# A change to a kernel

A Trainium2 kernel in Tile. Each change is traced through the code before it is run; then its result is given, and at the end why.

## The inputs

From the reference program:

~~~python
kernel_name = 'mk_adj_preln_d4_adj_64_70db6f'
~~~

The reference program's inputs, by name, type and shape:

~~~text
x: float32 [4096, 64]
adj: float32 [4096, 4096]
L0_gnn_intent_embeds: float32 [4096, 32]
L0_gnn_W_sp: float32 [6, 64, 32]
L0_gnn_a_sp: float32 [6, 64]
L0_gnn_W_int: float32 [2, 64, 32]
L0_gnn_a_int: float32 [2, 64]
L0_gnn_W_out: float32 [256, 64]
L0_gnn_a_out: float32 [128]
L1_gnn_r: float32 [1]
L1_gnn_w_att: float32 [128, 1]
L1_gnn_b_att: float32 [1]
L2_gnn_W: float32 [128, 64]
L2_gnn_b: float32 [64]
L3_gnn_weight: float32 [64, 64]
L3_gnn_bias: float32 [64]
~~~

## The kernel

This version passes the check below. Parts that the changes do not touch are left out, as marked.

~~~python
import math
from itertools import zip_longest
from contextlib import ExitStack, contextmanager
import concourse.bass as bass
import concourse.tile as tile
from concourse import bass_isa, mybir
from concourse.masks import make_identity
from concourse._compat import with_exitstack
F32 = mybir.dt.float32
BF16 = mybir.dt.bfloat16
F16 = mybir.dt.float16
F8 = mybir.dt.float8e4
# ... lines 13 to 19 left out
PSUM = bass.MemoryType.PSUM
DRAM = bass.MemoryType.DRAM
RMAX = bass_isa.ReduceOp.max
P = 128
N = 4096
NB = N // P
D = 64
G = 512
NG = N // G
GB = G // P
# ... lines 30 to 34 left out
MIN_NORM = 1e-15
PROJ_EPS = 0.004
CLIP = 1.0 - 1e-7
# ... lines 38 to 54 left out
NS = HW // G
# ... lines 56 to 89 left out
):
# ... lines 91 to 97 left out
    HO = NH * O
    D1 = D + 1
    cpool = ctx.enter_context(tc.tile_pool(name="const", bufs=1))
    npool = ctx.enter_context(tc.tile_pool(name="nodes", bufs=1))
    spool = ctx.enter_context(tc.tile_pool(name="small", bufs=2))
# ... lines 103 to 113 left out
    one_t = const(1.0, "one_t")
# ... lines 115 to 130 left out
    def layernorm_relu():
        with tc.tile_pool(name="ln", bufs=1) as wide:
# ... lines 133 to 142 left out
        nc.scalar.activation(var, var, AF.Sqrt, bias=eps_t, scale=1.0 / D)
# ... lines 144 to 147 left out
        ps = pool.tile([P, G], F32, name="tr", tag="misc")
# ... lines 149 to 152 left out
        ps = pool.tile([P, G], F32, name="row", tag="misc")
# ... lines 154 to 163 left out
        ps = ps_pool.tile([P, GB, width], F32, name="sumsT", tag="misc")
# ... lines 165 to 217 left out
        nc.scalar.activation(dst, t, AF.Exp, scale=1.0 - ALPHA)
    with ExitStack() as l0:
# ... lines 220 to 240 left out
        with ExitStack() as ha:
            hp = ha.enter_context(tc.tile_pool(name="heads", bufs=1))
            work = ha.enter_context(tc.tile_pool(name="hwork", bufs=2))
            ps_acc = ha.enter_context(tc.tile_pool(name="ps_acc", bufs=6, space=PSUM))
# ... lines 245 to 324 left out
            for g in range(NG):
# ... lines 326 to 355 left out
                for b in range(GB):
                    pt = ps.tile([P, NH // 2, P], F32, name="pairsT", tag="misc")
# ... lines 358 to 393 left out
        with ExitStack() as oa:
            hp = oa.enter_context(tc.tile_pool(name="outatt", bufs=1))
            work = oa.enter_context(tc.tile_pool(name="owork", bufs=2))
            ps_acc = oa.enter_context(tc.tile_pool(name="ps_oacc", bufs=2, space=PSUM))
# ... lines 398 to 427 left out
    with ExitStack() as l1:
        lp = l1.enter_context(tc.tile_pool(name="l1", bufs=1))
        wide = l1.enter_context(tc.tile_pool(name="l1wide", bufs=2))
        work = l1.enter_context(tc.tile_pool(name="l1work", bufs=3))
        ps_acc = l1.enter_context(tc.tile_pool(name="ps_vacc", bufs=2, space=PSUM))
        ps_dist = l1.enter_context(tc.tile_pool(name="ps_dist", bufs=2, space=PSUM))
        ps = l1.enter_context(tc.tile_pool(name="ps_l1", bufs=2, space=PSUM))
        KA = D + 2
        def scalar_tile(name):
            return lp.tile([P, 1], F32, name=name)
        rt, rabs, sqc, cc = (scalar_tile(n) for n in ("rt", "rabs", "sqc", "cc"))
# ... lines 439 to 473 left out
        pc = lp.tile([P, NB], F32, name="pc")
        nc.vector.tensor_scalar(pc, a, cneg, 1.0, ALU.mult, ALU.add)
        pm = lp.tile([P, NB], F32, name="pm")
        nc.vector.tensor_scalar(pm, pc, MIN_NORM, None, ALU.max)
        zn = norm_of(a, "zn")
        nc.vector.tensor_scalar(zn, zn, sqc, None, ALU.mult)
        zr = small("zr")
        nc.vector.reciprocal(zr, zn)
        nc.vector.tensor_scalar(zn, zn, CLIP, None, ALU.min)
        la, lb = small("la"), small("lb")
        nc.scalar.activation(la, zn, AF.Ln, bias=one_t, scale=1.0)
# ... lines 485 to 489 left out
        nrb = dot(h, wab[:, 1:2, :].to_broadcast([P, NB, D]), "nrb")
# ... lines 491 to 499 left out
        for dst, scale, fill in (
            (XA, 1.0, lambda t: (nc.vector.memset(t[:, :, D], 1.0),
                                 nc.vector.tensor_copy(t[:, :, D + 1], a))),
            (LDn, m2c, lambda t: (nc.vector.memset(t[:, :, D], 1.0),
                                  nc.vector.tensor_scalar(t[:, :, D + 1], a, c2, None, ALU.mult))),
            (LDs, -2.0, lambda t: (nc.vector.tensor_copy(t[:, :, D], a),
                                   nc.vector.memset(t[:, :, D + 1], 1.0))),
        ):
            aug = wide.tile([P, NB, KA], F32, name="aug", tag="wide")
# ... lines 509 to 616 left out
    with ExitStack() as l2:
        lp = l2.enter_context(tc.tile_pool(name="l2", bufs=1))
        work = l2.enter_context(tc.tile_pool(name="l2work", bufs=2))
        ps_acc = l2.enter_context(tc.tile_pool(name="ps_nacc", bufs=2, space=PSUM))
        ps = l2.enter_context(tc.tile_pool(name="ps_l2", bufs=3, space=PSUM))
# ... lines 622 to 669 left out
    with ExitStack() as l3:
        lp = l3.enter_context(tc.tile_pool(name="l3", bufs=1))
        work = l3.enter_context(tc.tile_pool(name="l3work", bufs=3))
        ps_acc = l3.enter_context(tc.tile_pool(name="ps_sacc", bufs=2, space=PSUM))
        ps = l3.enter_context(tc.tile_pool(name="ps_l3", bufs=2, space=PSUM))
# ... lines 675 to 689 left out
        after = lp.tile([P, P], BF16, name="after")
# ... lines 691 to 707 left out
        for g in range(NG):
            acc = ps_acc.tile([D, G], F32, name="sacc", tag="sacc")
            later = None
            for q in reversed(range(NQ)):
# ... lines 712 to 714 left out
                for t in reversed(range(JT)):
# ... lines 716 to 722 left out
                    if j > 0:
                        now = work.tile([P, G], BF16, name="later", tag="later")
# ... lines 725 to 774 left out
):
# ... lines 776 to 782 left out
    HO = NH * O
# ... lines 784 to 788 left out
    npool = ctx.enter_context(tc.tile_pool(name="nodes", bufs=1))
    spool = ctx.enter_context(tc.tile_pool(name="small", bufs=2))
# ... lines 791 to 804 left out
    one_t = const(1.0, "one_t")
# ... lines 806 to 812 left out
        for bs in halves:
# ... lines 814 to 827 left out
    def in_order():
# ... lines 829 to 832 left out
        last = {}
# ... lines 834 to 865 left out
    def inverse_root(name, v, pool):
        y, t = (pool.tile([P, v.shape[1]], F32, name=n, tag=n) for n in (name, name + "t"))
        nc.vector.tensor_scalar(
            y.bitcast(I32), v.bitcast(I32), -0.5, ROOT_BITS, ALU.mult, ALU.add
        )
        for _ in range(3):
            nc.gpsimd.tensor_tensor(t, y, y, ALU.mult)
            nc.gpsimd.tensor_tensor(t, t, v, ALU.mult)
            nc.gpsimd.tensor_scalar(t, t, -0.5, 1.5, ALU.mult, ALU.add)
            nc.gpsimd.tensor_tensor(y, y, t, ALU.mult)
        return y
    def norm_steps(bs, wide, tag, act=True, beside=(False,)):
        nb = bs.stop - bs.start
        hb = h[:, bs]
        mean = small("ln_mean", NB // 2)[:, 0:nb]
        nc.vector.tensor_reduce(mean, x[:, bs], AX.X, ALU.add)
        yield False
        nc.vector.tensor_scalar(mean, mean, 1.0 / D, None, ALU.mult)
        nc.vector.tensor_tensor(hb, x[:, bs], over(mean, D), ALU.subtract)
        yield False
        sq = wide.tile([P, nb, D], F32, name="ln_sq", tag=tag)
        if act:
            nc.scalar.activation(sq, hb, AF.Square)
        else:
            nc.vector.tensor_tensor(sq, hb, hb, ALU.mult)
        yield act
        var = small("ln_var", NB // 2)[:, 0:nb]
        nc.vector.tensor_reduce(var, sq, AX.X, ALU.add)
        if beside[0]:
            nc.gpsimd.tensor_scalar(var, var, 1.0 / D, LN_EPS, ALU.mult, ALU.add)
            yield True
            var = inverse_root("ln_root", var, wide)
            yield True
            yield True
        else:
            nc.scalar.activation(var, var, AF.Sqrt, bias=eps_t, scale=1.0 / D)
            yield True
            nc.vector.reciprocal(var, var)
        nc.vector.scalar_tensor_tensor(hb, hb, 0.0, over(var, D), ALU.max, ALU.mult)
        yield False
    def layernorm_relu(pool=None, tag="wide"):
        with ExitStack() as ln:
            wide = pool or ln.enter_context(tc.tile_pool(name="ln", bufs=2))
# ... lines 909 to 912 left out
        ps = pool.tile([P, G], F32, name="tr", tag="misc")
# ... lines 914 to 917 left out
        ps = pool.tile([P, G], F32, name="row", tag="misc")
# ... lines 919 to 928 left out
        ps = ps_pool.tile([P, GB, width], F32, name="sumsT", tag="misc")
# ... lines 930 to 942 left out
    with ExitStack() as l0:
# ... lines 944 to 1028 left out
        def transfers_after(src, *pairs):
            ins = nc.gpsimd.tensor_copy(tick.bitcast(src.dtype)[:, 0 : src.shape[1]], src)
# ... lines 1031 to 1156 left out
        with ExitStack() as pa:
            hp = pa.enter_context(tc.tile_pool(name="prep", bufs=1))
# ... lines 1159 to 1165 left out
            pm = ps.tile([P, HO], F32, name="pmh", tag="misc")
# ... lines 1167 to 1195 left out
            rows = spool.tile([P, 1], F32, name="rows")
# ... lines 1197 to 1202 left out
            now = value_tiles()
# ... lines 1204 to 1291 left out
        with ExitStack() as ha:
            hp = ha.enter_context(tc.tile_pool(name="heads", bufs=2))
# ... lines 1294 to 1296 left out
            ps_acc = ha.enter_context(tc.tile_pool(name="ps_acc", bufs=1, space=PSUM))
# ... lines 1298 to 1335 left out
            for hf in range(2):
# ... lines 1337 to 1345 left out
                for hd in range(NH):
                    first = hd == 0
# ... lines 1348 to 1361 left out
                    coming = iter(())
# ... lines 1363 to 1365 left out
                    if hf == 0 and hd + 1 < NH:
# ... lines 1367 to 1369 left out
                        now = value_tiles()
                        coming = value_steps(hd + 1, *now, zt, free[2])
                    elif hf == 0 or hd + 1 < NH:
                        now = value_tiles()
# ... lines 1374 to 1389 left out
                    def add_up(acc, values, moving, start, stop):
                        for k in range(NS):
                            ins = nc.tensor.matmul(
# ... lines 1393 to 1399 left out
                    def empty_rows():
# ... lines 1401 to 1403 left out
                        pf = ps.tile([P, GB, NS, NH], F32, name="pf", tag="misc")
# ... lines 1405 to 1422 left out
                    for j0 in range(0, NB, 2):
# ... lines 1424 to 1446 left out
                        def inside(of_b):
                            for i, j in enumerate(range(j0, j0 + 2)):
                                for n, (acc, y) in enumerate(parts):
                                    if (acc is accB) not in of_b:
                                        continue
                                    ins = add_up(
# ... lines 1453 to 1455 left out
                                        start=j == 0 and (n == 0 or acc is not parts[n - 1][0]),
                                        stop=j == NB - 1
                                        and (acc is not accB or n == len(parts) - 2 - spatial),
                                    )
                            return ins
# ... lines 1461 to 1463 left out
                        elif j0 == 0 and not first:
# ... lines 1465 to 1467 left out
                        for i, j in enumerate(range(j0, j0 + 2)):
                            for c in range(2):
                                cs = slice(c * O, (c + 1) * O)
# ... lines 1471 to 1485 left out
                        if first and j0 == 4:
                            dm = ps.tile([P, G], F32, name="dm", tag="misc")
                        if first and j0 >= 4:
# ... lines 1489 to 1500 left out
                        if first and j0 == NB - 6:
                            assert counted == NB
                            with behind(*done_at):
                                empty_rows()
                        if j0 == 0 and not first:
# ... lines 1506 to 1508 left out
                        if hf == 0 and first and j0 // 2 < NB // 4:
                            with behind(sums, *done_at):
# ... lines 1511 to 1517 stand in the diff
                        if j0 >= 2 and pending:
                            next(pending, None)
# ... lines 1520 to 1541 left out
                    def finish_unit(hf=hf, hd=hd, ev=ev, fme=fme):
# ... lines 1543 to 1547 left out
                        def by_block(s):
                            pt = ps.tile([P, GB, NS, O], F32, name="pt", tag="misc")
                            for b in range(GB):
                                nc.tensor.transpose(
                                    pt[:, b].rearrange("p k o -> p (k o)"),
# ... lines 1553 to 1555 left out
                            return pt
# ... lines 1557 to 1560 left out
                        pt, pt1 = by_block(0), by_block(1)
                        rd2 = work.tile([P, HB], F32, name="rd2", tag="rd2")
                        nc.vector.tensor_reduce(grouped(rd), pt[:, :, :, 0:3], AX.X, ALU.add)
                        nc.vector.tensor_reduce(grouped(rd2), pt[:, :, :, 3:6], AX.X, ALU.add)
# ... lines 1565 to 1568 left out
                        pt = by_block(2)
                        nc.vector.tensor_tensor(rd, rd, wh, ALU.mult)
                        nc.vector.tensor_tensor(rd, rd, rd2, ALU.subtract)
# ... lines 1572 to 1619 left out
                        if final:
                            extremes(1, slice(HB, NB - GB))
                        product(NS - 1)
                    pending = finish_unit()
            for _ in pending:
                pass
            with in_order():
                scores_row(1)
                extremes(2, slice(NB - GB, NB))
# ... lines 1629 to 1632 left out
        lq = ctx.enter_context(tc.tile_pool(name="l1", bufs=1))
        KX = 8
        KA = D + KX
        def scalar_tile(name):
            return lq.tile([P, 1], F32, name=name)
        rt, rabs, sqc, cc = (scalar_tile(n) for n in ("rt", "rabs", "sqc", "cc"))
# ... lines 1639 to 1642 left out
        def radii():
            nc.vector.scalar_tensor_tensor(rabs, rt, -1.0, rt, ALU.mult, ALU.max)
            nc.vector.reciprocal(sqc, rabs)
            nc.vector.tensor_tensor(cc, rt, rt, ALU.mult)
            nc.vector.reciprocal(cc, cc)
            nc.vector.tensor_tensor(c2, cc, cc, ALU.mult)
            nc.vector.tensor_scalar(m2c, cc, -2.0, None, ALU.mult)
            nc.vector.tensor_scalar(s2c, sqc, math.sqrt(2.0) * DIST_S, None, ALU.mult)
# ... lines 1651 to 1654 left out
            nc.vector.tensor_copy(ident16, ident)
# ... lines 1656 to 1662 left out
        a, pc, pm, pinv, pabs, left, nrb = (
            lq.tile([P, NB], F32, name=n) for n in ("a", "pc", "pm", "pinv", "pabs", "left", "nrb")
# ... lines 1665 to 1667 left out
        XC, XH, LC, LH = (
            t.bitcast(F16)[0:rows, i * N : (i + 1) * N]
            for t in (XA_all, LD_all)
            for i, rows in enumerate((P, KA))
        )
        C_XH, C_XL, C_XH2, C_EX, C_XH3, C_EL = 0, D, 2 * D, 3 * D, 3 * D + KX, 4 * D + KX
        ident16 = lq.tile([P, P], F16, name="ident16")
        MOV = lq.tile([P, N], BF16, name="MOV")
# ... lines 1676 to 1682 stand in the diff
            def scal(name):
                return work.tile([P, n], F32, name=name, tag=name, bufs=1)
            t = fat("hh")
            nc.scalar.activation(t, hb, AF.Square)
            ab, pcb, pib, pab = a[:, bs], pc[:, bs], pinv[:, bs], pabs[:, bs]
            nc.vector.tensor_reduce(ab, t, AX.X, ALU.add)
            yield False
# ... lines 1690 to 1715 stand in the diff
            e16 = work.tile([P, n, 2, 2], F16, name="e16", tag="e16", bufs=1)
            en = ef.rearrange("p i b -> p b i")
            nc.vector.tensor_copy(e16[:, :, :, 0], en)
            nc.vector.tensor_tensor(e16[:, :, :, 1], en, e16[:, :, :, 0], ALU.subtract)
# ... lines 1720 to 1739 stand in the diff
                    t, hb, wab[:, i : i + 1, :].to_broadcast([P, n, D]), ALU.mult
                )
                nc.vector.tensor_reduce(dst[:, bs], t, AX.X, ALU.add)
                yield False
            nc.vector.tensor_tensor(la, la, lb, ALU.subtract)
            nc.vector.scalar_tensor_tensor(la, la, 0.5, zr, ALU.mult, ALU.mult)
            nc.vector.tensor_tensor(left[:, bs], left[:, bs], la, ALU.mult)
            nc.vector.tensor_tensor(nrb[:, bs], nrb[:, bs], la, ALU.mult)
            nc.vector.tensor_scalar(nrb[:, bs], nrb[:, bs], bt, -1.0, ALU.add, ALU.mult)
# ... lines 1749 to 1753 left out
        def layer1_sides(bs, bank, aug):
            for b0 in range(bs.start, bs.stop, OB):
                sides = (XC, C_XL, P), (LC, C_XH, P), (XH, C_XH2, KA), (LH, C_XH3, KA)
                for dst, c, cols in sides:
# ... lines 1758 to 1767 stand in the diff
            tmp = lq.tile([P, n], F32, name="ptmp")
            lr_d = dram.tile([3, n * P], BF16, name="lr_d")
            nc.vector.tensor_copy(tmp, left[:, bs])
            for c in range(3):
                nc.vector.tensor_copy(p16[:, c], tmp)
# ... lines 1773 to 1779 stand in the diff
            nc.sync.dma_start(lr_d.rearrange("c (b p) -> (c b) p", b=n), rows)
            for r in range(0, 2 * O, O):
                nc.sync.dma_start(MOV[r : r + 3, bs.start * P : bs.stop * P], lr_d)
        HO2 = N // 4
        NK = HO2 // G
# ... lines 1785 to 1790 stand in the diff
            ps_acc = ob.enter_context(tc.tile_pool(name="ps_oacc", bufs=6, space=PSUM))
            ps = ob.enter_context(tc.tile_pool(name="ps_omisc", bufs=2, space=PSUM))
            vals = who[:, :, 0:D]
# ... lines 1794 to 1800 left out
            YB = hp.tile([P, NB, 2, D], F16, name="YBo")
            YC = hp.tile([P, NB, 2, D], F16, name="YCo")
# ... lines 1803 to 1806 left out
            YCn = hp.tile([P, NB // 8, 2, 2 * D], F16, name="YCn")
            negated = []
            aug = hp.tile([P, NB, C_EL + KX], F16, name="aug")
            meano = hp.tile([P, NK, 2, D], F16, name="meano")
# ... lines 1811 to 1824 left out
            for u in range(4):
                us = slice(u % 2 * HO2, (u % 2 + 1) * HO2)
# ... lines 1827 to 1832 left out
            psv = ps.tile([P, 8, D], F32, name="psv", tag="misc")
# ... lines 1834 to 1916 left out
            def finish_unit(u, evs, between=lambda: None):
# ... lines 1918 to 1960 left out
                for k, nm in enumerate(moved):
                    b0 = u * OB + k * GB
# ... lines 1963 to 1965 left out
            for u in range(4):
# ... lines 1967 to 1973 left out
                for q in range(NQ):
# ... lines 1975 to 1977 left out
                    for t in range(0, JT, 2):
# ... lines 1979 to 1992 left out
                        B2.append(B)
                        if t:
# ... lines 1995 to 2000 left out
                            if u == 1 and j0 == 2:
                                with behind(kept.ins):
                                    nc.gpsimd.memset(MOV, 0.0)
                        products = [(accB, YB[:, j0 : j0 + 2], B), (accC, YC[:, j0 : j0 + 2], C)]
                        if whole:
                            products[1] = accC, YC[:, j0 : j0 + 2], edges.bitcast(F8)
                            yn = YCn[:, j0 // 8].rearrange("p i (s d) -> p i s d", d=D)
                            products.append((accC, yn, B))
                        for acc, Y, E in products:
                            for i in range(2):
                                for k in range(NK):
                                    sums = nc.tensor.matmul(
# ... lines 2013 to 2016 left out
                                        stop=acc is accB and j0 + i == NB - 1,
                                    )
                    with behind(sums.ins):
                        for t in range(JT):
                            j = q * JT + t
                            fl = dict(start=(j == 0), stop=(j == NB - 1))
                            for k in range(NK):
                                ks = slice(k * G, (k + 1) * G)
# ... lines 2025 to 2033 left out
                                    rhs=m[:, t, ks].bitcast(F8),
                                    **fl,
# ... lines 2036 to 2049 stand in the diff
                nc.vector.tensor_copy(evD, dd)
                em = work.tile([P, G], F16, name="emo", tag="emo", bufs=1)
                nc.vector.tensor_scalar(em, evD, 0.0, None, ALU.is_equal)
                evs = [evD]
                for k in range(NK):
                    ev = work.tile([P, G], F32, name="evB", tag="evB", bufs=NK)
                    (nc.vector.tensor_copy if k else nc.scalar.copy)(ev, accB[k])
                    evs.append(ev)
                for k in range(NK):
# ... lines 2059 to 2067 left out
                    evs.append(ev)
                pending = (u, evs)
            side = lambda: ps_acc.tile([P, OB * P], F16, name="trd", tag="acc")
            asked = []
            coming = layer1_sides(slice(0, NB - OB), side, aug)
            def ask(n=1):
                for _ in range(n):
                    asked.extend(s for s in (next(coming, None),) if s)
            def bring(copy):
                copy(*asked.pop(0))
            with in_order():
                ask()
                bring(nc.scalar.copy)
                between = iter((1, 2, 1, 1, 0))
                def beside_unit():
                    n = next(between)
                    ask(n)
                    if n == 2:
                        bring(nc.vector.tensor_copy)
# ... lines 2087 to 2112 stand in the diff
        nc.vector.tensor_reduce(way[:, 0:1], pc, AX.X, ALU.max)
        nc.vector.tensor_reduce(way[:, 1:2], pc, AX.X, ALU.min)
        nc.vector.tensor_scalar(way[:, 1:2], way[:, 1:2], -1.0, None, ALU.mult)
        nc.vector.scalar_tensor_tensor(tmp, pc, -1.0, pc, ALU.mult, ALU.min)
# ... lines 2117 to 2120 left out
        nc.vector.scalar_tensor_tensor(tmp, nrb, -1.0, nrb, ALU.mult, ALU.max)
# ... lines 2122 to 2137 left out
        nc.vector.tensor_scalar(w1, w1, 0.0, None, ALU.is_gt)
        nc.vector.tensor_copy(bad[:, 4 * NB + 2 : 4 * NB + 3], w1)
    def pairs_fast(es, VT, nodes, scales):
# ... lines 2141 to 2147 stand in the diff
        for r in range(0, 2 * O, O):
            nc.gpsimd.memset(one3[r : r + 3, :], 1.0)
# ... lines 2150 to 2157 stand in the diff
        ends, beside, seen = [], [True], set()
        edges, sig, far, accs, squares = {}, {}, {}, {}, {}
        with ExitStack() as ss:
            ps_u = ss.enter_context(tc.tile_pool(name="ps_u", bufs=2, space=PSUM))
            ps_l = ss.enter_context(tc.tile_pool(name="ps_l", bufs=2, space=PSUM))
            ps_f = ss.enter_context(tc.tile_pool(name="ps_f", bufs=2, space=PSUM))
# ... lines 2164 to 2173 left out
            def score_pair(src, tgt, b0):
                if b0 == 0:
# ... lines 2176 to 2178 left out
                for b in range(b0, b0 + 2):
# ... lines 2180 to 2183 left out
                    pls.append(pl)
                for k, pl in enumerate(pls):
                    rs = slice(k * O, (k + 1) * O)
# ... lines 2187 to 2189 left out
                for k, pl in enumerate(pls):
                    j = src * GB + b0 + k
                    nc.scalar.activation(
                        sg[:, b0 + k, :], pl, AF.Sigmoid, bias=rb[:, j : j + 1], scale=1.0
                    )
            def distance(gi, gj, b):
                if b == 0:
                    far[gi, gj] = work.tile([P, GB, G], F32, name="yt", tag="yt", bufs=3)
                js = slice((gj * GB + b) * P, (gj * GB + b + 1) * P)
# ... lines 2199 to 2201 left out
                nc.scalar.activation(
# ... lines 2203 to 2205 left out
                    bias=nb_t,
                    scale=2.0 * DIST_K / (DIST_S * DIST_S),
                )
            def square(gi, gj, b0):
                sq = work.tile([P, 2, G], F32, name="sqy", tag="sqy", bufs=3)
                nc.scalar.activation(
                    sq, far[gi, gj][:, b0 : b0 + 2, :], AF.Square, bias=fsq_t, scale=1.0
# ... lines 2213 to 2220 left out
            def weigh(gi, gj):
                for b0 in range(0, GB, 2):
                    w = sig[gj, gi][:, b0 : b0 + 2, :]
                    nc.vector.scalar_tensor_tensor(
                        w, far[gi, gj][:, b0 : b0 + 2, :], F_K3, w, ALU.add, ALU.mult
                    )
            def turn(gi, gj, t0):
                F_, v = far[gi, gj], sig[gi, gj]
                for t in range(t0, t0 + 2):
                    pf = ps_f.tile([P, G], F32, name="pf", tag="pf")
                    for b in range(GB):
                        nc.tensor.transpose(
                            pf[:, b * P : (b + 1) * P], F_[:, b, t * P : (t + 1) * P], ident
                        )
                    nc.vector.scalar_tensor_tensor(
                        v[:, t, :], pf, F_K3, v[:, t, :], ALU.add, ALU.mult
                    )
            def add_up(acc, low, row, src, w, start, stop):
                cols, r, n = (slice(0, D), low, D) if row is None else (slice(D1 - 32, D1), row, 32)
                nc.tensor.matmul(
                    acc[r : r + n, :], lhsT=XQ[:, src, cols], rhs=w, start=start, stop=stop
                )
            def sums(gi, gj, t0):
                begin, end = (gi, gj) in first, (gi, gj) in final
# ... lines 2245 to 2249 left out
                if gi == gj:
                    j = gj * GB + t0
                    last = t0 + 2 == GB
                    add_up(accj, 0, None, j, w[:, t0], t0 == 0, last)
                    add_up(acci, D, None, j + 1, w[:, t0 + 1], begin and t0 == 0, end and last)
# ... lines 2255 to 2259 left out
            def last_column(gi, gj, t0):
                acci, accj, w = accs[gi], accs["j"], sig[gj, gi]
                begin, end = (gi, gj) in first, (gi, gj) in final
# ... lines 2263 to 2270 left out
                    return
                v = sig[gi, gj]
                for k in range(2):
# ... lines 2274 to 2279 stand in the diff
                    seen.add(gj)
                    nc.vector.tensor_copy(VT[:, grp(gj)], accj)
                else:
                    nc.vector.tensor_tensor(VT[:, grp(gj)], VT[:, grp(gj)], accj, ALU.add)
                if (gi, gj) in final:
                    assert gi in seen
                    acci = accs.pop(gi)
# ... lines 2287 to 2295 stand in the diff
            def check_edges(n):
                for _ in range(n):
                    if len(todo) + len(ahead) > CHECKS_2 + CHECKS_3:
                        check_rows(work, CHECKS_2 + CHECKS_3)
            def end_nodes(s, most):
                while ends and most:
                    if beside[0] and s % 2 == 0 and ends[0][1] < 2:
                        return
                    wait = next(ends[0][0], None)
                    ends[0][1] += 1
                    if wait is None:
                        ends.pop(0)
                    most = 0 if wait else most - 1
# ... lines 2309 to 2320 stand in the diff
                            score_pair(*ways(*soon)[s // 2], s % 2 * 2)
                        if s == 0 and done:
                            last_column(*done, 2)
                            bring(*done)
                        if s % 2 == 0 and now and now[0] != now[1]:
                            turn(*now, s)
                        if s % 2 and now:
                            sums(*now, s - 1)
                        if s == 2 and now:
                            last_column(*now, 0)
                        if later:
                            distance(*later, s)
                            if s % 2:
                                square(*later, s - 1)
# ... lines 2335 to 2348 stand in the diff
        V, hb, ab = VQ[:, bs, 0:D], h[:, bs], a[:, bs]
        def scal(name):
            return wide.tile([P, n], F32, name=name, tag=name)
        def fat(name):
            return wide.tile([P, n, D], F32, name=name, tag="fat")
        for g in range(bs.start // GB, bs.stop // GB):
            pt = bank()[:, 0 : GB * D1].rearrange("p (b d) -> p b d", d=D1)
            for b in range(GB):
                c = (g * GB + b) * P
                nc.tensor.matmul(
                    pt[:, b, :], lhsT=VT[:, c : c + P], rhs=fold_v, start=True, stop=True
                )
            gs = slice(g * GB, (g + 1) * GB)
            nc.vector.tensor_tensor(VQ[:, gs, :], pt, over(pabs[:, gs], D1), ALU.mult)
            yield False
        t = fat("xv")
# ... lines 2365 to 2372 left out
        t = fat("xg")
        nc.vector.tensor_tensor(t, hb, over(g, D), ALU.mult)
        yield False
        nc.vector.tensor_tensor(V, V, t, ALU.subtract)
        t = fat("vv")
# ... lines 2378 to 2380 left out
        nc.vector.tensor_tensor(xu, xu, g, ALU.subtract)
# ... lines 2382 to 2385 left out
        nc.vector.tensor_scalar(un, uu, MIN_NORM, None, ALU.max)
        if beside[0]:
            norm, un = un, inverse_root("un_root", un, wide)
# ... lines 2389 to 2393 left out
        else:
            nc.scalar.activation(un, un, AF.Sqrt)
# ... lines 2396 to 2398 left out
            nc.vector.reciprocal(un, un)
# ... lines 2400 to 2441 left out
        yield from norm_steps(bs, wide, "fat", beside=beside)
    VALH = float(1 << 12)
    VBITS = 128.0
    def layers_fast(es, wide, nodes, ends, parts, ready, VT):
        HO2 = N // 4
        NK = HO2 // G
# ... lines 2448 to 2459 left out
        ps = es.enter_context(tc.tile_pool(name="ps_l23", bufs=2, space=PSUM))
        lp = es.enter_context(tc.tile_pool(name="l2f", bufs=1))
        work = es.enter_context(tc.tile_pool(name="l2fwork", bufs=2))
# ... lines 2463 to 2468 left out
        for i, unit in enumerate((1.0 / VALH, 1.0 / (LO * VALH))):
# ... lines 2470 to 2489 left out
        ends.append(nodes(0, lambda: ps.tile([P, G], F32, name="pvt", tag="misc"), [False]))
        with in_order():
            for quarter, after in zip(ends, ends[1:] + [iter(())]):
                most = 12
                for wait in quarter:
                    for _ in range(min(1, most) if wait else 0):
# ... lines 2496 to 2533 left out
        for b0 in reversed(range(0, NB, GB)):
# ... lines 2535 to 2541 left out
        def layer2_group(b0, part, deg):
# ... lines 2543 to 2574 left out
            for wait in norm_steps(bs, work, "sq2"):
# ... lines 2576 to 2606 left out
        ps_acc = es.enter_context(tc.tile_pool(name="ps_sacc", bufs=2, space=PSUM))
# ... lines 2608 to 2747 left out
        edges, accs, last, ready = None, {}, None, None
# ... lines 2749 to 2797 left out
        def bring(u, ev):
            for k in range(NK):
                b0 = (u * NK + k) * GB
                pn = ps.tile([P, GB, D], F32, name="pn3", tag="misc")
                for b in range(GB):
                    nc.tensor.matmul(
                        pn[:, b, :],
                        lhsT=ev[:, k, b * P : (b + 1) * P],
                        rhs=fold_3,
                        start=True,
                        stop=True,
                    )
                og = work.tile([P, GB, D], F32, name="og", tag="og")
                nc.vector.tensor_tensor(og, pn, x[:, b0 : b0 + GB, :], ALU.add)
                nc.sync.dma_start(
                    out[b0 * P : (b0 + GB) * P, :].rearrange("(b p) f -> p b f", p=P), og
                )
        with in_order():
            for n in range(4 * PAIRS):
# ... lines 2817 to 2830 left out
                next(chains, None)
                if n == PAIRS:
                    later_ranks()
                if n in (2 * PAIRS, 2 * PAIRS + 2):
                    next(flags, None)
                done = add_up(*last) if last else None
                if ready:
                    bring(*ready)
                ready, last = done, (u, j0, w)
            nc.vector.tensor_reduce(bad[:, 0:1], bad, AX.X, ALU.add)
            bring(*add_up(*last))
        assert not todo and not ahead
    with ExitStack() as es:
        vp = es.enter_context(tc.tile_pool(name="vq", bufs=1))
        wide = es.enter_context(tc.tile_pool(name="finwide", bufs=2))
        VT = vp.tile([P, N], F32, name="VT")
        fold_v = vp.tile([P, D1], F32, name="fold_v")
        f, f2, kp, pf, ac2 = (
            vp.tile([P, NB], F32, name=n) for n in ("finf", "finf2", "kp", "finpf", "ac2")
        )
        def scales():
            nc.vector.tensor_copy(fold_v[:, 0:D], ident[:, 0:D])
# ... lines 2853 to 2858 stand in the diff
            nc.vector.tensor_tensor(f2, f, f, ALU.mult)
            nc.vector.tensor_tensor(pf, f, pc, ALU.mult)
            nc.vector.reciprocal(kp, pm)
            nc.vector.tensor_scalar(kp, kp, sqc, None, ALU.mult)
            nc.vector.tensor_scalar(ac2, a, c2, None, ALU.mult)
        HH, SS = (
            t.rearrange("p (b s d) -> p b s d", s=2, d=D)
            for t in (XA_all.bitcast(F16)[:, 0:N], XA_all.bitcast(F16)[:, N:])
        )
        ready = []
        def nodes(b0, bank, beside):
            bs = slice(b0, b0 + QB)
            yield from finish_steps(
                bs, XQ, VT, fold_v, pabs, f, f2, kp, pf, ac2, wide, bank, beside
            )
            hs = wide.tile([P, QB, D], F32, name="hs", tag="fat")
            nc.scalar.activation(HH[:, bs, 0, :], h[:, bs], AF.Copy, scale=VALH)
            yield True
            ready.append(
                nc.vector.scalar_tensor_tensor(
                    hs, h[:, bs], VALH, HH[:, bs, 0, :], ALU.mult, ALU.subtract
                )
            )
            nc.scalar.activation(HH[:, bs, 1, :], hs, AF.Copy, scale=LO)
        with ExitStack() as pe:
            ends = pairs_fast(pe, VT, nodes, scales)
        el.close()
        layers_fast(es, wide, nodes, ends, (HH, SS), ready, VT)
# ... lines 2887 to 2919 left out
def kernel(**inputs):
# ... lines 2921 to 2927 left out
    for name in _INS:
# ... lines 2929 to 2931 left out
        args.append(nc.dram_tensor(f"in_{name}_dram", a.shape, _mybir.dt.from_np(a.dtype), kind="ExternalInput").ap())
    for i, (shape, dtype) in enumerate(_OUTS):
        dt = _mybir.dt.from_np(_np.dtype(dtype))
        args.append(nc.dram_tensor(f"out_{i}_dram", shape, dt, kind="ExternalOutput").ap())
# ... lines 2936 to 2940 left out
~~~

## The check

Each version is built for the chip and then run in the instruction-level simulator with its race detector on. The run must end, and the outputs must be finite and agree with the reference within bounds. A version can fail by a data race, a semaphore race, a deadlock, NaN or inf, wrong values, a read of memory that it has not written, or a refusal by the build. The simulator fills memory that was never written with NaN and refuses most reads of bytes that still belong to an earlier tile. Tile gives a tile its slot at its first write; tiles of one tag take their slots in the order in which the code first writes them, while other ready work may be reordered; a deadlock over slots is found when the kernel is built.

## Change 1, to the kernel above

~~~diff
--- before.py
+++ after.py
@@ -1511,7 +1511,7 @@
                                 other_products(j0 // 2)
                         if hf == 0 and first and j0 == NB // 2:
                             load_products(zt, hd + 1)
-                        if j0 >= (NB // 2 + 4 if first else NB // 2 - 4):
+                        if j0 >= (NB - 8 if first else NB // 2 - 4):
                             with behind(*done_at):
                                 for _ in range(2 if first else 1):
                                     next(coming, None)
@@ -1676,7 +1676,7 @@
         last_log = []
         def layer1_nodes(bs, work, aug, last=False):
             n = bs.stop - bs.start
-            yield from norm_steps(bs, work, "fat")
+            yield from norm_steps(bs, work, "fat", beside=(last,))
             hb = h[:, bs]
             def fat(name):
                 return work.tile([P, n, D], F32, name=name, tag="fat")
@@ -1690,26 +1690,29 @@
             nc.vector.tensor_scalar(pcb, ab, cneg, 1.0, ALU.mult, ALU.add)
             zn, zr, la, lb = scal("zn"), scal("zr"), scal("la"), scal("lb")
             nc.vector.tensor_scalar(zn, ab, MIN_NORM, None, ALU.max)
-            nc.scalar.activation(zn, zn, AF.Sqrt)
             if last:
-                nc.scalar.preload_act_table_set("natural_log")
+                root = inverse_root("zn_root", zn, work)
+                nc.gpsimd.tensor_tensor(zn, zn, root, ALU.mult)
+            else:
+                nc.scalar.activation(zn, zn, AF.Sqrt)
             nc.vector.reciprocal(pib, pcb)
             ps2 = scal("pis2")
             nc.vector.tensor_scalar(ps2, pib, s2c, None, ALU.mult)
             t = fat("xs")
             nc.vector.tensor_tensor(t, hb, over(ps2, D), ALU.mult)
-            xh = aug[:, bs, C_XH : C_XH + D]
+            xh = aug[:, :, C_XH : C_XH + D]
             nc.scalar.copy(xh, t)
             yield False
-            nc.vector.tensor_scalar(zn, zn, sqc, None, ALU.mult)
-            nc.vector.reciprocal(zr, zn)
-            nc.vector.tensor_scalar(zn, zn, CLIP, None, ALU.min)
-            nc.scalar.activation(la, zn, AF.Ln, bias=one_t, scale=1.0)
-            nc.scalar.copy(aug[:, bs, C_XH2 : C_XH2 + D], xh)
-            last_log[:] = [nc.scalar.activation(lb, zn, AF.Ln, bias=one_t, scale=-1.0).ins]
-            if last:
-                nc.scalar.preload_act_table_set("sigmoid_and_others")
-            nc.vector.tensor_tensor(aug[:, bs, C_XL : C_XL + D], t, xh, ALU.subtract)
+            def logs():
+                nc.vector.tensor_scalar(zn, zn, sqc, None, ALU.mult)
+                nc.vector.reciprocal(zr, zn)
+                nc.vector.tensor_scalar(zn, zn, CLIP, None, ALU.min)
+                nc.scalar.activation(la, zn, AF.Ln, bias=one_t, scale=1.0)
+                last_log[:] = [nc.scalar.activation(lb, zn, AF.Ln, bias=one_t, scale=-1.0).ins]
+            if not last:
+                logs()
+            nc.scalar.copy(aug[:, :, C_XH2 : C_XH2 + D], xh)
+            nc.vector.tensor_tensor(aug[:, :, C_XL : C_XL + D], t, xh, ALU.subtract)
             ef = work.tile([P, 2, n], F32, name="ef", tag="ef", bufs=1)
             nc.vector.tensor_scalar(ef[:, 1], ps2, 8.0, None, ALU.mult)
             nc.vector.scalar_tensor_tensor(ef[:, 0], ab, 0.125, ps2, ALU.mult, ALU.mult)
@@ -1720,20 +1723,23 @@
             for i in range(2):
                 c = C_EX + 4 * i
                 nc.vector.tensor_copy(
-                    aug[:, bs, c : c + 4].rearrange("p b (k e) -> p b k e", e=2),
+                    aug[:, :, c : c + 4].rearrange("p b (k e) -> p b k e", e=2),
                     e16[:, :, i].unsqueeze(2).to_broadcast([P, n, 2, 2]),
                 )
                 c = C_EL + 4 * i
                 nc.vector.tensor_scalar(
-                    aug[:, bs, c : c + 4].rearrange("p b (k e) -> p b k e", e=2),
+                    aug[:, :, c : c + 4].rearrange("p b (k e) -> p b k e", e=2),
                     e16[:, :, 1 - i].unsqueeze(3).to_broadcast([P, n, 2, 2]),
                     -0.5,
                     None,
                     ALU.mult,
                 )
-            nc.vector.tensor_copy(aug[:, bs, C_XH3 : C_XH3 + D], xh)
+            nc.vector.tensor_copy(aug[:, :, C_XH3 : C_XH3 + D], xh)
             nc.vector.scalar_tensor_tensor(pab, pib, -1.0, pib, ALU.mult, ALU.max)
             yield False
+            if last:
+                logs()
+                yield True
             for i, dst in enumerate((left, nrb)):
                 t = fat("hw")
                 nc.vector.tensor_tensor(
@@ -1758,10 +1764,12 @@
                     pt = bank()
                     for b in range(OB):
                         nc.tensor.transpose(
-                            pt[:cols, b * P : (b + 1) * P], aug[:, b0 + b, c : c + cols], ident16
+                            pt[:cols, b * P : (b + 1) * P],
+                            aug[:, b0 - bs.start + b, c : c + cols],
+                            ident16,
                         )
                     yield dst[:, b0 * P : (b0 + OB) * P], pt[:cols]
-        def layer1_scores(bs, ps):
+        def layer1_scores(bs, bank):
             n = bs.stop - bs.start
             parts = lq.tile([P, 3, n], F32, name="parts")
             p16 = lq.tile([P, 3, n], BF16, name="p16")
@@ -1773,7 +1781,7 @@
                 if c < 2:
                     nc.vector.tensor_tensor(tmp, tmp, p16[:, c], ALU.subtract)
             nc.vector.tensor_copy(parts, p16)
-            pt = ps.tile([3 * n, P], F32, name="ppt", tag="misc")
+            pt = bank()[0 : 3 * n, 0:P]
             nc.tensor.transpose(pt, parts.rearrange("p c b -> p (c b)"), ident)
             rows = lq.tile([3 * n, P], BF16, name="prows")
             nc.vector.tensor_copy(rows, pt)
@@ -1785,6 +1793,7 @@
         OB = HO2 // P
         el = ctx.enter_context(ExitStack())
         wlast = el.enter_context(tc.tile_pool(name="wlast", bufs=2, side="right"))
+        aug_last = wlast.tile([P, OB, C_EL + KX], F16, name="aug_last", tag="aug", bufs=1)
         with ExitStack() as ob:
             hp = ob.enter_context(tc.tile_pool(name="outatt", bufs=1))
             work = ob.enter_context(tc.tile_pool(name="owork", bufs=2))
@@ -2036,14 +2045,17 @@
                                 )
                     if q == 0 and pending:
                         finish_unit(*pending)
-                        beside = layer1_nodes(slice((u - 1) * OB, u * OB), work, aug)
+                        us1 = slice((u - 1) * OB, u * OB)
+                        beside = layer1_nodes(us1, work, aug[:, us1])
                         pending = None
                     elif u:
                         for _ in range(2):
                             next(beside, None)
                 assert not u or next(beside, None) is None
                 if u == 3:
-                    layer1_scores(slice(0, NB - OB), ps)
+                    layer1_scores(
+                        slice(0, NB - OB), lambda: ps.tile([P, G], F32, name="ppt", tag="misc")
+                    )
                     with behind(*last_log):
                         nc.scalar.preload_act_table_set("sigmoid_and_others")
                 evD = work.tile([P, G], F32, name="evD", tag="evD", bufs=1)
@@ -2087,26 +2099,23 @@
                     elif n == 1:
                         bring(nc.scalar.copy)
                 finish_unit(*pending, beside_unit)
-                nc.scalar.preload_act_table_set("sqrt_and_others")
-                ask(3)
-                bring(nc.scalar.copy)
-                chain = layer1_nodes(slice(NB - OB, NB), wlast, aug, True)
-                for copy in (None, None, 1, 0, 1, 0, 0, None):
-                    next(chain)
-                    ask()
-                    if copy is not None:
-                        bring(nc.vector.tensor_copy if copy else nc.scalar.copy)
-                rest = layer1_sides(slice(NB - OB, NB), side, aug)
-                for copy in (nc.scalar.copy, nc.vector.tensor_copy) * 2:
-                    ask()
-                    while asked:
-                        bring(nc.vector.tensor_copy)
-                    copy(*next(rest))
-                assert next(coming, None) is None
-                for _ in chain:
-                    pass
-                layer1_scores(slice(NB - OB, NB), ps)
-    nc.vector.tensor_scalar(pm, pc, MIN_NORM, None, ALU.max)
+                for k in range(7):
+                    ask(2)
+                    bring(nc.vector.tensor_copy if k % 2 else nc.scalar.copy)
+                assert not asked and next(coming, None) is None
+        def last_unit(bank, rb):
+            bs = slice(NB - OB, NB)
+            chain = layer1_nodes(bs, wlast, aug_last, True)
+            for _ in range(10):
+                yield next(chain)
+            sides = layer1_sides(bs, lambda: bank().bitcast(F16), aug_last)
+            for side in sides:
+                yield True
+                nc.vector.tensor_copy(*side)
+            yield from chain
+            layer1_scores(bs, bank)
+            yield True
+            nc.vector.tensor_scalar(rb[:, bs], nrb[:, bs], -1.0, None, ALU.mult)
     def ranges():
         way = lq.tile([P, 5], F32, name="way")
         tmp = small("wayt")
@@ -2141,7 +2150,8 @@
         fp = es.enter_context(tc.tile_pool(name="pf", bufs=1))
         one3 = fp.tile([P, P], BF16, name="one3")
         rb = fp.tile([P, NB], F32, name="rb")
-        nc.vector.tensor_scalar(rb, nrb, -1.0, None, ALU.mult)
+        seen_b = slice(0, NB - OB)
+        nc.vector.tensor_scalar(rb[:, seen_b], nrb[:, seen_b], -1.0, None, ALU.mult)
         noid = fp.tile([P, P], BF16, name="noid")
         nc.vector.tensor_scalar(noid, ident, -2.0 * LMAX - 200.0, None, ALU.mult)
         nc.gpsimd.memset(one3, 0.0)
@@ -2150,8 +2160,8 @@
         work = es.enter_context(tc.tile_pool(name="pfwork", bufs=2))
         def grp(g):
             return slice(g * G, (g + 1) * G)
-        rows = [[(0, 0)], [(1, 1)]]
-        rows += [[(gi, gj) for gj in range(gi + 1)] for gi in reversed(range(2, NG))]
+        rows = [[(0, 0)], [(1, 1)], [(2, gj) for gj in range(3)]]
+        rows += [[(gi, gj) for gj in range(gi + 1)] for gi in reversed(range(3, NG))]
         rows.append([(1, 0)])
         jobs = [job for row in rows for job in row]
         first, final = ({row[k] for row in rows} for k in (0, -1))
@@ -2274,6 +2284,8 @@
                     c = t0 + k
                     add_up(accj, 0, D + k * 32, gi * GB + c, v[:, c], t0 == 0, t0 > 0)
                     add_up(acci, 0, k * 32, gj * GB + c, w[:, c], begin and t0 == 0, end and t0 > 0)
+            def bank():
+                return ps_f.tile([P, G], F32, name="pf", tag="pf")
             def bring(gi, gj):
                 accj = accs.pop("j")
                 if gj not in seen:
@@ -2287,9 +2299,8 @@
                     for to, r in ((0, D), (D, 0)):
                         half = VT[to : to + D, grp(gi)]
                         nc.vector.tensor_tensor(half, half, acci[r : r + D], ALU.add)
-                    if gi % 2 == 0 and gi:
-                        bank = lambda: ps_f.tile([P, G], F32, name="pf", tag="pf")
-                        ends.append([nodes(gi * GB, bank, beside), 0])
+                    if gi in (3, 4, 6):
+                        ends.append([nodes(gi // 2 * 2 * GB, bank, beside), 0])
                 del far[gi, gj]
                 for way in ways(gi, gj):
                     del sig[way], edges[way]
@@ -2309,12 +2320,14 @@
             def job(n):
                 return jobs[n] if 0 <= n < len(jobs) else None
             load_edges(*jobs[0])
+            unit = last_unit(bank, rb)
             with in_order():
                 for n in range(-2, len(jobs) + 1):
                     done, now, soon, later = (job(n + k) for k in range(-1, 3))
                     if later and n + 2 > 0:
                         load_edges(*later)
                     if n == 3:
+                        assert next(unit, None) is None
                         scales()
                     for s in range(4):
                         if soon and s // 2 < len(ways(*soon)):
@@ -2335,14 +2348,14 @@
                         busy = bool(ends)
                         beside[0] = n < len(jobs) - 1
                         if now:
-                            end_nodes(s, 4 if not soon else 1 + s % 2 * (now[0] < 4) if s else 0)
+                            end_nodes(s, 4 if not soon else 1 + (2 < n and now[0] < 4) if s else 0)
+                        next(unit, None)
                         if s == 1 and soon:
                             factor(*soon)
-                        if n > 1 and soon and s % 2 == 0:
+                        if n > 2 and soon and s % 2 == 0:
                             check_edges(1 if busy else 2 if s or now[0] == now[1] else 1)
                         if s == 3 and soon:
                             weigh(*soon)
-                            check_edges(4 if n < 0 else 0)
         return [e[0] for e in ends]
     def finish_steps(bs, VQ, VT, fold_v, pabs, f, f2, kp, pf, ac2, wide, bank, beside):
         n = bs.stop - bs.start
@@ -2853,6 +2866,7 @@
             nc.vector.tensor_tensor(
                 fold_v[:, D:], ident[:, D + 31 : D + 32], ident[:, P - 1 :], ALU.add
             )
+            nc.vector.tensor_scalar(pm, pc, MIN_NORM, None, ALU.max)
             nc.vector.tensor_scalar(pabs, pabs, sqc, 2.0 * F_C, ALU.mult, ALU.mult)
             nc.vector.tensor_scalar(f, pm, hrow, None, ALU.mult)
             nc.vector.tensor_tensor(f, f, pc, ALU.mult)
~~~

### Trace

1. The diff in order:
   - The heads loop starts stepping `coming` at `j0 >= NB - 8` when `first`.
   - `layer1_nodes` passes `beside=(last,)` and takes a pre-sliced `aug`. When last it uses `inverse_root` plus a GpSimd multiply instead of Sqrt, and delays `logs()`.
   - `layer1_sides` indexes `b0 - bs.start + b`. `layer1_scores` takes `bank`.
   - A new `aug_last` is allocated in `wlast`.
   - The final side copies become seven rounds. The last unit's work becomes the generator `last_unit`, run inside `pairs_fast` on `ps_f` banks.
   - `pm` moves into `scales`. `rb` is written in two parts.
   - Row 2 moves early. The `ends` triggers become 3, 4, 6. The end-node and edge-check pacing changes.

2. First hunk. `j0` takes 24, 26, 28, 30 with two `next` calls each, so 8 steps instead of 12. `next(coming, None)` tolerates either count. The lines of `value_steps`, which fix how many steps `coming` has, are left out.

3. Shapes of `aug`. For units 0 to 2 `aug[:, us1]` has 8 blocks, and inside it `aug[:, :, ...]` matches n = 8. Sides for `slice(0, NB - OB)` have start 0, so the index is b0 + b on the whole tile. The last unit has bs = 24..32 and b0 = 24, so the index is 0..7 in `aug_last`, which has OB = 1024/128 = 8 blocks. Width C_EL + KX = 264 + 8 = 272, giving 8·272·2 = 4352 bytes. Both bases agree. Growth is small and the whole total cannot be formed.

4. Do the seven rounds balance? Units 0 to 2 give 3·4 = 12 sides. Before the rounds there is one ask and one bring. Then `between` gives asks 1+2+1+1 = 5 with four brings, assuming `finish_unit` calls it at least four times. That makes 6 asked and 5 brought. Round k=0 reaches 8 asked, k=1 10, k=2 12. Brings reach 5+7 = 12, so `asked` is empty and `coming` returns None. The most outstanding at once is 5, against six `acc` buffers. The assert holds.

5. Yields of the last chain. `norm_steps` with beside True: mean, subtract, square, var, root, a further one, and the final multiply make 7. Then `ab` 8, `xh` 9, `pab` 10. All `aug_last` columns are written before yield 10: C_XH, C_XH2, C_XL, the C_EX and C_EL groups, C_XH3. `last_unit` takes exactly 10, so its transposes read written bytes. Logs is 11, the two products 12 and 13. Lines 1749 to 1753 are left out.

6. Timing of `last_unit`. There is one `next` per s from n = -2. Steps 1 to 10 end at n=0, s=1. Sides yield at steps 11 to 14 (n=0 s=2 to n=1 s=1), and the fourth copy comes in step 15. Steps 15 to 18 are the chain's rest, with one yield in the left-out lines, step 19 (n=2, s=2) runs `layer1_scores`, and step 20 writes `rb[:, 24:32]` and ends. Twenty calls precede n=3, so `assert next(unit, None) is None` holds. One extra hidden yield would still pass.

7. Does an early job read group 6 or 7? Jobs are (0,0), (1,1), (2,0), (2,1), (2,2), (7,0). `distance` for job 5 runs at n=3 and its scores at n=4. The unit ended at n=2, s=3. Distances and scores before that touch groups 0 to 2 only, and `rb[:, 0:24]` was written at the start. This is what moving row 2 forward provides.

8. Can the `pf` tag deadlock? A side's bank stays held until the next unit step copies it. `turn` takes two banks in turn, so a held side during it would leave it one of the two slots. Sides are held from n=0 s=2 to n=1 s=2, where `now` is (0,0) or (1,1), and `turn` is skipped on diagonals. At n=2 `turn` runs, but `layer1_scores` allocates, transposes and copies inside one step. No bank is held across a turn.

9. Legality. `bank().bitcast(F16)` gives 1024 columns in 2 KiB, equal to OB·P. The f16 transpose writes aligned even runs, which the Trainium skill's page "PSUM — Partial Sum Buffer" says land correctly. The score transpose is f32 on 24 partitions. GpSimd's new operands `zn`, `root`, `var` are SBUF tiles, so its lack of a PSUM port does not matter. The Ln calls keep no explicit preload, as unit 0's do after Sqrt; per the ScalarE page the back end places a load before an activation that needs one.

10. Numerics of the root. `zn` is at least 1e-15; the inverse root near 3e7 squares to 1e15, well inside fp32. Three Newton steps refine the bit guess. `zn * root` gives the root, positive, so `reciprocal(zr, zn)` stays finite after scaling by `sqc`.

11. Moved readers. `pm` is now computed in `scales()` at n=3, just before `f` and `kp` read it, with `pc` complete. `pabs` is scaled in place there too, after the last unit wrote it at step 10. Where `ranges()` is called is left out.

12. Row order. (2,0) and (2,1) add into seen groups; (2,2) copies group 2, then adds `acci`, so the `gi in seen` assert holds. End nodes: row 4 final starts block 16, row 3 final starts block 8 after all of groups 2 and 3, row 6 starts 24. Block 0 comes in `layers_fast`. The four quarters are covered after their last additions.

13. Do chains leave a bank call after `ps_f` closes? Row 4's chain gets n=31 to 34, three calls of up to two steps each, then n=35 has four calls of up to four. Row 3's chain needs only its first two steps there. The chain's hidden yields prevent an exact count, yet room of about 24 plus 16 steps looks adequate.

14. Edge checks. The old order gave 4 plus roughly 83; the new one has n=3..19 giving 17·3+3 = 54 and n=20..34 at least 30, so 84. The later checks that empty `todo` and `ahead` for `assert not todo and not ahead` are in left-out lines. Nothing printed shows a shortfall.

15. Forecast. The riskiest new access is the last unit's side banks and columns being used beside the pairs loop; the diagonal `now` at n=0 and 1 and the first group-7 distance at n=3 close it. The pacing in steps 13 and 14 remains the residual risk, as a build-time assert. A pass is expected.

Verdict before the run: it passes the check (chance of passing: 77 in 100).

### Result

The version passed the check. It also gave the right result on a Trainium2 chip.

## Why change 1 passed

A near version produced NaN or inf:

~~~text
NonfiniteError: pf_18934 has 903 nan elements, 0.688934326171875%
~~~

From that version to this one:

~~~diff
--- before.py
+++ after.py
@@ -2107,5 +2107,5 @@
             bs = slice(NB - OB, NB)
             chain = layer1_nodes(bs, wlast, aug_last, True)
-            for _ in range(9):
+            for _ in range(10):
                 yield next(chain)
             sides = layer1_sides(bs, lambda: bank().bitcast(F16), aug_last)
~~~

The easiest place to break is the handover in `last_unit`. `chain` must have written all of `aug_last` before `layer1_sides` transposes it. With `beside` true, `norm_steps` yields seven times. `layer1_nodes` then yields after `ab` (8), after `nc.scalar.copy(xh, t)` (9), and after the `pab` line (10).

Between yields 9 and 10 stand the writes of `C_XH2`, `C_XL`, the `C_EX` and `C_EL` groups, and `C_XH3`. `for _ in range(10)` therefore puts every one of them ahead of the first transpose.

With `range(9)` only `C_XH` is written. The first side, `(XC, C_XL, P)`, reads `C_XL` and `C_XH2` before any code writes them. The message names a `pf` tile. Its 903 NaN at 0.6889 percent imply 131072 elements, which is 128 by 1024: a `pf` bank seen through `bank().bitcast(F16)`. The deciding rule is that the code must write a tile's columns before it reads them. The simulator's NaN fill alone does not explain the count: had no code ever written those bytes, every element of the first side would be NaN. Most of the bytes were therefore probably left by earlier use of the same memory and read as finite F16 values. Where the 903 come from is not shown, so the exact columns are only likely.

The calls also fit: the unit ends on its twentieth call, at n=2, before `assert next(unit, None) is None` at n=3.

The trace in hindsight. The forecast was right. Step 5 decided it: it counted ten yields and listed the `aug_last` columns written by then, which is exactly what the near version lacks. Step 15 named the `pf` banks and `aug_last` columns but credited the diagonal jobs rather than `range(10)`; step 5 had already supplied that reason.

Recounting confirms 12 sides and 36 jobs.

Step 13 rested on a guess. A true yield ends a call's budget, so its 24 plus 16 steps are only a ceiling. Steps 2, 5, 11 and 14 met left-out lines. The pass settles the unit assert, the edge-check assert and the bank use of the end chains.

To carry over. When a generator's steps are consumed by a fixed count before another reader starts, count its yields on the branch actually taken and list which columns are written between the last two.
